# A change to a kernel

A Trainium2 kernel in raw Bass. Each change is traced through the code before it is run; then its result is given, and at the end why.

## The inputs

From the reference program:

~~~python
kernel_name = 'mk_flamingo_gated_d1_seqx_r4_47a221'
~~~

The reference program's inputs, by name, type and shape:

~~~text
x: float32 [8, 512, 256]
ctx_1024: float32 [8, 512, 256]
mask_Bx1x1xS2_ff0: float32 [8, 1, 1, 512]
g_xattn: float32 [1]
g_ffn: float32 [1]
L0_xattn_cq_w: float32 [256, 256]
L0_xattn_cq_b: float32 [256]
L0_xattn_ck_w: float32 [256, 256]
L0_xattn_ck_b: float32 [256]
L0_xattn_cv_w: float32 [256, 256]
L0_xattn_cv_b: float32 [256]
L0_xattn_co_w: float32 [256, 256]
L0_xattn_co_b: float32 [256]
L0_xattn_co_g: float32 [256]
L0_xattn_co_be: float32 [256]
L0_xattn_sq_w: float32 [256, 256]
L0_xattn_sq_b: float32 [256]
L0_xattn_sk_w: float32 [256, 256]
L0_xattn_sk_b: float32 [256]
L0_xattn_sv_w: float32 [256, 256]
L0_xattn_sv_b: float32 [256]
L0_xattn_so_w: float32 [256, 256]
L0_xattn_so_b: float32 [256]
L0_xattn_so_g: float32 [256]
L0_xattn_so_be: float32 [256]
L0_xattn_fi_w: float32 [256, 1024]
L0_xattn_fi_b: float32 [1024]
L0_xattn_fo_w: float32 [1024, 256]
L0_xattn_fo_b: float32 [256]
L0_xattn_fo_g: float32 [256]
L0_xattn_fo_be: float32 [256]
L0_ffn_rms_weight: float32 [256]
L0_ffn_gate_w: float32 [8, 256]
L0_ffn_w1: float32 [8, 896, 256]
L0_ffn_w2: float32 [8, 256, 896]
L0_ffn_w3: float32 [8, 896, 256]
~~~

## The kernel

This version passes the check below. Parts that the changes do not touch are left out, as marked.

~~~python
import concourse.bass as bass
from concourse import mybir
from contextlib import ExitStack
F32 = mybir.dt.float32
F32R = mybir.dt.float32r
BF16 = mybir.dt.bfloat16
U32 = mybir.dt.uint32
I32 = mybir.dt.int32
ALU = mybir.AluOpType
ACT = mybir.ActivationFunctionType
AX = mybir.AxisListType
P = 128
B, S, D = 8, 512, 256
H, DH = 16, 16
F = 1024
I = 896
NE = 8
QT = S // P
KD = D // P
KF = F // P
NP_ = H // 2
G = 4
NG = H // G
# ... lines 24 to 29 left out
GR = GT * P
T = B * S
STEPS = (2 * T + NE * (GR - 1)) // GR
STEPS += STEPS % 2
# ... lines 34 to 40 stand in the diff
BLOCK = 64
# ... lines 42 to 59 stand in the diff
    name = name.strip("<>")
    return name[:-1] if name[-1].isdigit() else name
def present(name, before, after, after2):
    if name.startswith("<"):
        return bool(before)
    if name.startswith(">>"):
        if not after2:
            return False
        return after2[0] or kind_of(name) not in ("ctx", "norm")
# ... lines 69 to 91 left out
def positive(count):
    return not isinstance(count, int) or count > 0
def split_products(hi_l, lo_l, hi_r, lo_r):
    return [(hi_l, hi_r), (hi_l, lo_r), (lo_l, hi_r)]
def attention_phase(nc, ctx, A, scratch):
    sb = lambda name, shape, dt=F32: ctx.enter_context(nc.sbuf_tensor(name, shape, dt))
    sem = lambda name: ctx.enter_context(nc.semaphore(name))
    ident = A["ident"]
# ... lines 100 to 103 left out
    col_of = lambda l, what, mt: cols[:, 6 * l + 2 * what + mt:6 * l + 2 * what + mt + 1]
    K, V, O = 1, 2, 3
    neg_half = sb("neg_half", [P, QT])
# ... lines 107 to 113 stand in the diff
            nc.sbuf_tensor("mask_hi", [B + 1, S], F32R) as mask_hi, \
            nc.sbuf_tensor("mask_lo", [B + 1, S], F32R) as mask_lo, \
            nc.psum_tensor("folded", [P, 2, D], F32) as folded, \
            nc.semaphore("weights_in") as weights_in, nc.semaphore("hi_made") as hi_made, \
            nc.semaphore("cleared") as cleared, nc.semaphore("spread") as spread, \
            nc.semaphore("fold_mm") as fold_mm, nc.semaphore("mask_raw_in") as mask_raw_in, \
            nc.semaphore("mask_hi_made") as mask_hi_made, \
            nc.semaphore("mask_lo_made") as mask_lo_made, \
            nc.semaphore("mask_zero") as mask_zero, nc.semaphore("ones_made") as ones_made, \
            nc.semaphore("mask_kept") as mask_kept, nc.Block() as block:
        @block.sync
        def _(sp):
# ... lines 126 to 132 left out
            sp.dma_start(scratch["masks"][0], mask_hi[:, :].bitcast(F32)).then_inc(mask_kept, 16)
            sp.wait_ge(mask_lo_made, 1)
            sp.dma_start(scratch["masks"][1], mask_lo[:, :].bitcast(F32)).then_inc(mask_kept, 16)
            sp.wait_ge(weights_in, 16 * (2 + len(ATTN_ROWS)))
            sp.wait_ge(mask_kept, 32)
        @block.vector
# ... lines 139 to 145 stand in the diff
            for row in (32, 96):
                dve.memset(qst[row:row + 32, :, :, :].bitcast(F32), 1.0)
            dve.wait_ge(mask_raw_in, 16)
            dve.tensor_scalar(mask_hi[:, :], mask_raw[:, :], 1 / SCALE, None, ALU.mult) \
# ... lines 150 to 155 left out
            for l in range(2):
                for k in range(KD):
                    dve.tensor_copy(v_bias[:, KD * l + k], col_of(l, 2, k).to_broadcast([P, P])) \
                        .then_inc(spread, 1)
# ... lines 160 to 169 left out
        def _(pe):
            pe.wait_ge(spread, 2 * KD)
            for l in range(2):
                for k in range(KD):
                    ins = pe.matmul(folded[:, l], v_bias[:, KD * l + k], w_raw[:, 4 * l + O, k],
                                    start=k == 0, stop=k == KD - 1)
            ins.then_inc(fold_mm, 1)
        @block.gpsimd
        def _(pool):
            pool.memset(kst[32:64, :, :, :].bitcast(F32), 1.0).then_inc(ones_made, 1)
            pool.wait_ge(ones_made, 1)
            pool.memset(kst[96:128, :, :, :].bitcast(F32), 1.0).then_inc(ones_made, 1)
            pool.wait_ge(ones_made, 2)
            for j in range(1, 8, 2):
                pool.wait_ge(hi_made, j + 1)
                pool.tensor_tensor(w_lo[:, j], w_raw[:, j], w_hi[:, j].bitcast(F32), ALU.subtract)
    parts = sb("parts", [P, 2, 2, S], F32R)
    staged = sb("staged", [P, STAGES, S])
    probs = A["spare"]
    a_hi = sb("a_hi", [P, KD, S], F32R)
    a_lo = sb("a_lo", [P, KD, S], F32R)
    ctx_hi = sb("ctx_hi", [P, KD, S], F32R)
# ... lines 192 to 204 stand in the diff
    var_eps = sb("var_eps", [P, 2, QT])
    rstd = sb("rstd", [P, 2, QT])
    settled = sb("settled", [P, 1])
    rden = sb("rden", [P, QT, G])
    ps = ctx.enter_context(nc.psum_tensor("ps", [P, 8, S], F32))
    SCORE, MAXIMA, OUT, MISC = 0, SCORE_BANKS, SCORE_BANKS + MAX_BANKS, SCORE_BANKS + MAX_BANKS + 1
    x_in, ctx_in, mask_in = sem("x_in"), sem("ctx_in"), sem("mask_in")
    x_stats, x_aggr, x_var, x_root, x_normed = (sem("x_" + n) for n in LN_STEPS)
    tr_ctx, ctx_up, ctx_hi_made, ctx_lo_made = (
        sem(n) for n in ("tr_ctx", "ctx_up", "ctx_hi_made", "ctx_lo_made"))
    tr_in, in_up, in_hi_made, in_lo_made = (
        sem(n) for n in ("tr_in", "in_up", "in_hi_made", "in_lo_made"))
    qk_mm, qk_up, qk_hi_made, qk_lo_made = (
        sem(n) for n in ("qk_mm", "qk_up", "qk_hi_made", "qk_lo_made"))
    tb_mm, tb_up, c_hi_made, c_lo_made = (
        sem(n) for n in ("tb_mm", "tb_up", "c_hi_made", "c_lo_made"))
# ... lines 221 to 228 stand in the diff
                                          ("ev_made", "at_tr", "rden_made", "at_norm"))
    o_mm, sum_made = sem("o_mm"), sem("sum_made")
    res_made, gain_made, shift_made, stored = (
        sem(n) for n in ("res_made", "gain_made", "shift_made", "stored"))
    t_stats, t_aggr, t_var, t_root, t_normed = (sem("t_" + n) for n in LN_STEPS)
# ... lines 234 to 258 left out
    def max_bank(m, par):
        return MAXIMA + (m + par * 64) % MAX_BANKS
# ... lines 261 to 265 left out
    def max_place(m):
        return m // 16, m // 8 % 2, m // 2 % 4, m % 2
    with nc.Block() as block:
# ... lines 269 to 280 stand in the diff
                    sp.wait_ge(tr_ctx, b * KD)
                sp.dma_start(ctx_tok[:, :, :], A["ctx"][b]).then_inc(ctx_in, 16)
            def load_mask(u, par, cross, b):
# ... lines 284 to 288 left out
                src = scratch["masks"][:, which:which + 1, :] if isinstance(which, int) \
                    else scratch["masks"][:, bass.ds(which, 1), :]
                for half in range(2):
                    row = BLOCK * half + MASK_ROW
                    sp.dma_start(kst[row:row + 2, par, :, :].bitcast(F32),
                                 src.to_broadcast([2, NP_, S])).then_inc(mask_in, 16)
# ... lines 295 to 300 left out
            def load_stack(u, par, kq, mt):
# ... lines 302 to 304 left out
                for slot, part in enumerate(STACKED[kq]):
                    src = scratch["parts"][kq, mt, part].rearrange("(a h d) n -> h d a n", a=4, h=2)
                    for half in range(2):
                        row = BLOCK * half + DH * slot
# ... lines 309 to 324 stand in the diff
                    .then_inc(stored, 16)
            def start(now, after):
# ... lines 327 to 332 stand in the diff
                    for kq in range(2):
# ... lines 334 to 367 stand in the diff
                sp.dma_start(A["fo_raw"], A["fo_w"]).then_inc(A["gelu_weights_in"], 16)
                store(u, *now)
            run(sp, start, period, end)
            sp.wait_ge(stored, 16 * 2 * B)
        @block.gpsimd
        def _(pool):
            def spread_row(name):
                return rows[name][:, :].unsqueeze(1).to_broadcast([P, QT, D])
            def root(n, var, done, count):
                pool.wait_ge(var, count)
                pool.tensor_tensor(rstd[:, n], var_eps[:, n], neg_half[:, :], ALU.pow) \
                    .then_inc(done, 1)
                pool.wait_ge(done, count)
            def split(hi, lo, stage, up, hi_made, lo_made, count):
                pool.wait_ge(up, count)
                pool.tensor_copy(hi, staged[:, stage]).then_inc(hi_made, 1)
                pool.wait_ge(hi_made, count)
                pool.tensor_tensor(lo, staged[:, stage], hi.bitcast(F32), ALU.subtract) \
                    .then_inc(lo_made, 1)
            def item(name, stage, u, cross, b):
# ... lines 388 to 404 left out
                          qk_lo_made, u * 4 + 2 * n + what + 1)
                elif kind == "tb":
                    if positive(2 * u):
# ... lines 408 to 439 stand in the diff
                        pool.tensor_scalar(sum_tok[:, qt], sum_tok[:, qt], mv[:, 1, qt, 0:1],
                                           rstd[:, 1, qt:qt + 1], ALU.subtract, ALU.mult) \
                            .then_inc(t_normed, 1)
                    pool.wait_ge(t_normed, u * QT + QT)
                    pool.tensor_tensor(sum_tok[:, :, :], sum_tok[:, :, :],
                                       spread_row("co_g" if cross else "so_g"), ALU.mult) \
                        .then_inc(gain_made, 1)
                    pool.wait_ge(gain_made, u + 1)
                    pool.tensor_tensor(sum_tok[:, :, :], sum_tok[:, :, :],
                                       spread_row("co_be" if cross else "so_be"), ALU.add) \
# ... lines 450 to 457 stand in the diff
                        item(name, places.get(name), 0, *now)
            def period(u, par, now, before, after, after2):
                places = {name: stage for slot in period_banks(before, after, after2)
                          for name, _, stage in slot}
                for name in POOL_ITEMS:
                    if present(name, before, after, after2):
# ... lines 464 to 481 left out
        def _(act):
            held = {}
            def up(ready, done, count, bank, stage, name, u, b, bias=None):
                act.wait_ge(ready, count)
# ... lines 486 to 488 left out
                if bias is None:
                    act.activation(staged[:, stage], ps[:, bank], ACT.Copy).then_inc(done, 1)
# ... lines 491 to 493 left out
            def item(name, bank, stage, u, cross, b, par):
# ... lines 495 to 502 left out
                elif kind in ("k", "q"):
                    what = "kq".index(kind)
                    up(qk_mm, qk_up, u * 4 + 2 * n + what + 1, bank, stage, name, u, b,
                       col_of(0 if cross else 1, what, n))
                elif kind == "v":
                    act.wait_ge(v_mm, u * 2 + n + 1)
# ... lines 509 to 519 stand in the diff
                    if name[0] == ">":
                        item(name[1:], bank, stage, 1, *after, 1)
                    else:
                        item(name, bank, stage, 0, *now, 0)
            def outputs(u, g):
                act.wait_ge(pv_mm, u * (NG * QT) + QT * g + QT)
                act.activation(ev[:, :], ps[:, OUT], ACT.Copy).then_inc(ev_made, 1)
# ... lines 527 to 531 left out
            def period(u, par, now, before, after, after2):
                banks = period_banks(before, after, after2)
                last = [(in_lo_made, (u + 2) * KD)] if after else []
                held.update({n: list(last) for n in range(STAGES)})
                late = []
                for s in range(SLOTS):
                    for half in range(2):
                        e = 2 * s + half
                        act.wait_ge(score_mm, u * 64 + e + 1)
                        if positive(u * (NG * QT) + (e - 8) // 4 + 1):
                            act.wait_ge(pv_mm, u * (NG * QT) + (e - 8) // 4 + 1)
                        act.activation(probs[:, e % 8], ps[:, score_bank(e, par)], ACT.Exp,
                                       scale=SCALE).then_inc(exp_made, 1)
                        if half == 0:
# ... lines 546 to 549 left out
                            late = []
                    if s % 8 == 1 and (s > 8 or before):
                        outputs(u if s > 8 else u - 1, (s // 8 - 1) % NG)
                    late = banks[s]
# ... lines 554 to 559 left out
        def _(dve):
            def item(name, bank, u, cross, b, par):
                kind, n = kind_of(name), int(name[-1])
                bank += MISC
                if kind == "at":
                    dve.wait_ge(at_tr, u * NG + n + 1)
                    src = ps[:, bank].rearrange("p (q j d) -> p q j d", q=QT, j=G)
                    if positive(u * NG + n):
                        dve.wait_ge(at_norm, u * NG + n)
                    dve.reciprocal(rden[:, :, :], src[:, :, :, DH]).then_inc(rden_made, 1)
                    dve.wait_ge(rden_made, u * NG + n + 1)
                    dve.tensor_tensor(
# ... lines 572 to 574 left out
                        ALU.mult).then_inc(at_norm, 1)
                elif kind == "o":
                    dve.wait_ge(o_mm, u * 2 + n + 1)
                    if n == 0:
                        dve.wait_ge(res_made, u + 1)
                        if positive(u):
# ... lines 581 to 590 stand in the diff
                    dve.bn_aggr(mv[:, n, qt], stats[:, n, qt]).then_inc(s_aggr, 1)
# ... lines 592 to 605 stand in the diff
                    dve.wait_ge(nz_made, u * NG + g - 1)
# ... lines 607 to 622 stand in the diff
                for s in range(SLOTS):
                    for name, bank, _ in late:
                        item(name.strip("<>"), bank, *whose(name, u, now, before, after, after2),
                             1 - par if name[0] in "<>" else par)
                    late = [n for n in banks[s] if kind_of(n[0]) in ("at", "o")]
                    for m in (2 * s + LEAD, 2 * s + LEAD + 1):
                        if m < 64:
# ... lines 630 to 639 stand in the diff
            taken = {n: [] for n in range(MISC_BANKS)}
            def frees(name, u, b):
                kind, n = kind_of(name), int(name[-1])
                return {"ctx": lambda: (ctx_up, b * KD + n + 1),
                        "in": lambda: (in_up, u * KD + n + 1),
                        "tb": lambda: (tb_up, u * KD + n + 1),
# ... lines 646 to 652 stand in the diff
                for qt in range(QT):
                    ins = pe.transpose(ps[:, bank, qt * P:(qt + 1) * P],
                                       src[:, qt, mt * P:(mt + 1) * P], ident[:, :])
                return ins
            def product(out, left, right):
                terms = [t for ls, rs in zip(left, right) for t in split_products(*ls, *rs)]
                for n, (l_, r_) in enumerate(terms):
                    ins = pe.matmul(out, l_, r_, start=n == 0, stop=n == len(terms) - 1)
                return ins
            def item(name, place, u, cross, b):
                for s, count in taken[place]:
                    pe.wait_ge(s, count)
# ... lines 665 to 669 left out
                key_side = (ctx_hi, ctx_lo) if cross else (a_hi, a_lo)
                if kind == "ctx":
                    pe.wait_ge(ctx_in, b * 16 + 16)
                    turn(bank, ctx_tok, n).then_inc(tr_ctx, 1)
                elif kind == "in":
                    if cross:
# ... lines 676 to 682 stand in the diff
                        pe.wait_ge(in_lo_made, u * KD + KD)
                        if cross:
                            pe.wait_ge(ctx_lo_made, b * KD + KD)
# ... lines 686 to 688 left out
                elif kind == "v":
                    for t in range(2):
                        c = slice((2 * n + t) * P, (2 * n + t + 1) * P)
                        ins = product(ps[:, bank, t * D:(t + 1) * D],
# ... lines 693 to 704 stand in the diff
                        ins = pe.transpose(ps[:, bank, qt * P:(qt + 1) * P],
                                           ev[:, qt * P:(qt + 1) * P], ident[:, :])
                    ins.then_inc(at_tr, 1)
                elif kind == "tb":
                    pe.wait_ge(at_norm, u * NG + 2 * n + 2)
                    turn(bank, at_tok, 0).then_inc(tb_mm, 1)
                elif kind == "o":
                    if n == 0:
                        pe.wait_ge(c_lo_made, u * KD + KD)
                    for t in range(2):
                        c = slice((2 * n + t) * P, (2 * n + t + 1) * P)
                        ins = product(ps[:, bank, t * D:(t + 1) * D],
                                      [(c_hi[:, k, c], c_lo[:, k, c]) for k in range(KD)],
                                      [w(O, k, slice(0, D)) for k in range(KD)])
                    ins.then_inc(o_mm, 1)
            def maximum(u, m, par):
                g, i, qt, half = max_place(m)
                pair = 2 * g + i
# ... lines 723 to 725 left out
                    if m == 0:
                        pe.wait_ge(mask_in, 32 * u + 32)
                before = last_in_bank(m, par, MAX_BANKS)
# ... lines 729 to 736 stand in the diff
                before = last_in_bank(e, par, SCORE_BANKS)
                if positive(u * 64 + before + 1):
                    pe.wait_ge(exp_made, u * 64 + before + 1)
                block = slice(BLOCK * half, BLOCK * half + SCORE_ROWS)
                pe.matmul(ps[:, score_bank(e, par)], kst[block, par, pair, kt * P:(kt + 1) * P],
                          qst[block, par, pair, :], start=True, stop=True).then_inc(score_mm, 1)
            def values(u, g, kt, par):
                pe.wait_ge(exp_made, u * 64 + 16 * g + 4 * kt + 4)
                if kt == 0:
                    if positive(u * NG + g):
                        pe.wait_ge(ev_made, u * NG + g)
                    if g == 0:
                        pe.wait_ge(v_made, u * 2 + 2)
                for j in range(G):
                    ins = pe.matmul(ps[32 * j:32 * j + 32, OUT], vaug[:, par, kt, G * g + j],
                                    probs[:, (4 * kt + j) % 8], start=kt == 0, stop=kt == QT - 1,
                                    tile_position=(0, 32 * j))
                ins.then_inc(pv_mm, 1)
            def start(now, after):
                for name, place, _ in start_banks():
                    if name[0] == ">":
                        item(name[1:], place, 1, *after)
                    else:
                        item(name, place, 0, *now)
                    for m in START_MAXIMA.get(name, ()):
                        maximum(0, m, 0)
            def end(u, now):
                values(u, NG - 1, QT - 1, u % 2)
# ... lines 765 to 775 stand in the diff
                    g, kt, i = s // 8, s // 2 % 4, s % 2
                    if s % 8 == 0:
                        pe.wait_ge(nm_in, 64 * (u * NG + g + 1))
                    for half in range(2):
                        score(u, 2 * s + half, par)
                    for m in (2 * s + LEAD, 2 * s + LEAD + 1):
# ... lines 782 to 793 left out
def gelu_phase(nc, ctx, A, scratch):
    sb = lambda name, shape, dt=F32: ctx.enter_context(nc.sbuf_tensor(name, shape, dt))
    sem = lambda name: ctx.enter_context(nc.semaphore(name))
    ident, topv, slots, tanh_g = A["ident"], A["topv"], A["slots"], A["tanh_g"]
# ... lines 798 to 807 left out
    before = sb("before", [P, P], BF16)
# ... lines 809 to 811 left out
    with nc.sbuf_tensor("gate_raw", [P, KD, NE], F32) as gate_raw, \
            nc.sbuf_tensor("g_raw", [P, 2], F32) as g_raw, \
            nc.semaphore("weights_in") as weights_in, \
            nc.semaphore("hi_made") as hi_made, \
            nc.semaphore("lo_made") as lo_made, \
            nc.semaphore("ones_made") as ones_made, \
            nc.semaphore("iota_made") as iota_made, \
            nc.semaphore("tanh_made") as tanh_made, \
# ... lines 820 to 859 left out
    resid = sb("g_resid", [P, 2, QT, D])
    x_tok = sb("gx_tok", [P, 2, QT, D])
# ... lines 862 to 871 left out
    stats = sb("g_stats", [P, 3, QT, 6])
    mv = sb("g_mv", [P, 3, QT, 2])
    var_eps = sb("g_var_eps", [P, 3, QT])
    rstd = sb("g_rstd", [P, 3, QT])
# ... lines 876 to 883 left out
    place = sb("place", [P, QT, NE])
# ... lines 885 to 888 left out
    ps = ctx.enter_context(nc.psum_tensor("ps_g", [P, 8, S], F32))
    FI, FO, MISC = 0, 2, 6
    BANK = {"hn0": 6, "hn1": 7, "lg": 6, "in0": 7, "rank": 6, "in1": 7}
    x2_in, x_in = [sem("x2_in0"), sem("x2_in1")], [sem("gx_in0"), sem("gx_in1")]
    tr_in, a_hi_made, a_lo_made = sem("g_tr_in"), sem("a_hi_made"), sem("a_lo_made")
    res_made = sem("g_res_made")
# ... lines 895 to 897 left out
    sum_made = sem("g_sum_made")
    s_stats, s_aggr, s_var, s_root, s_normed = (sem("s_" + n) for n in LN_STEPS)
# ... lines 900 to 905 left out
    stored = sem("g_stored")
# ... lines 907 to 923 left out
    with nc.Block() as block:
# ... lines 925 to 945 left out
        def _(pool):
# ... lines 947 to 950 left out
            def row(name):
# ... lines 952 to 1021 left out
        def _(dve):
# ... lines 1023 to 1031 left out
            def moments(n, src, in_stats, in_aggr, count):
                for qt in range(QT):
                    dve.bn_stats(stats[:, n, qt], src[:, qt]).then_inc(in_stats, 1)
                dve.wait_ge(in_stats, count * QT)
                dve.tensor_copy(settled[:, :], stats[:, n, 0, 0:1])
                for qt in range(QT):
                    dve.bn_aggr(mv[:, n, qt], stats[:, n, qt]).then_inc(in_aggr, 1)
                dve.wait_ge(in_aggr, count * QT)
# ... lines 1040 to 1191 left out
            def turn(bank, src, mt):
                for qt in range(QT):
                    ins = pe.transpose(ps[:, bank, qt * P:(qt + 1) * P],
                                       src[:, qt, mt * P:(mt + 1) * P], ident[:, :])
                return ins
# ... lines 1197 to 1269 left out
def expert_phase(nc, ctx, A, scratch):
    sb = lambda name, shape, dt=F32: ctx.enter_context(nc.sbuf_tensor(name, shape, dt))
    sem = lambda name: ctx.enter_context(nc.semaphore(name))
    ident, experts, running = A["ident"], A["experts"], A["running"]
# ... lines 1274 to 1278 left out
    ps = ctx.enter_context(nc.psum_tensor("ps_e", [P, 8, 512], F32))
    with nc.sbuf_tensor("steps_f", [P, STEPS], F32) as steps_f, \
# ... lines 1281 to 1297 left out
        def _(dve):
# ... lines 1299 to 1323 left out
            expert, begun, spare, inside, row = (found[:, m] for m in range(5))
# ... lines 1325 to 1372 left out
    x_in = [sem("x_in0"), sem("x_in1")]
# ... lines 1374 to 1394 left out
    with nc.Block() as block:
# ... lines 1396 to 1500 left out
        def _(pe):
            def turn_rows(i, n, k, mt):
# ... lines 1503 to 1506 left out
                for t in range(GT):
                    ins = pe.transpose(ps[:, 7, t * P:(t + 1) * P],
                                       x_raw[:, k, t, mt * P:(mt + 1) * P], ident[:, :])
                ins.then_inc(xt_mm, 1)
            def up(n, k, it):
# ... lines 1512 to 1514 left out
                for c in range(2):
# ... lines 1516 to 1521 left out
                    for m, (left, right) in enumerate(terms):
                        ins = pe.matmul(ps[:, 2 * slot + c, 0:GR], left, right, start=m == 0,
                                        stop=m == len(terms) - 1)
                    ins.then_inc(up_mm, 1)
            def down(n, k, it):
# ... lines 1527 to 1532 left out
                for t in range(GT):
# ... lines 1534 to 1536 left out
                    for m, (left, right) in enumerate(terms):
                        ins = pe.matmul(ps[:, 4 + t, 0:D], left, right, start=it == 0 and m == 0,
# ... lines 1539 to 1557 left out
def combine_phase(nc, ctx, A, scratch, out):
    sb = lambda name, shape, dt=F32: ctx.enter_context(nc.sbuf_tensor(name, shape, dt))
    sem = lambda name: ctx.enter_context(nc.semaphore(name))
# ... lines 1561 to 1567 left out
    gap_made, exp_made, share_made, sum_made, out_sent = (
        sem(n) for n in ("gap_made", "share_exp", "share_made", "sum_made", "out_sent"))
    with nc.Block() as block:
# ... lines 1571 to 1598 left out
        def _(dve):
# ... lines 1600 to 1611 left out
            for b in range(B):
# ... lines 1613 to 1615 left out
                for s in range(2):
                    if s:
                        dve.wait_ge(sum_made, QT * (2 * b + 1))
                    for qt in range(QT):
                        n = QT * b + qt
                        dve.scalar_tensor_tensor(res[:, k, qt], picked[:, k, s, qt],
                                                 share[:, 2 + s, n:n + 1], res[:, k, qt],
                                                 ALU.mult, ALU.add).then_inc(sum_made, 1)
def build(nc, A, out):
    with ExitStack() as ctx:
        sb = lambda name, shape, dt=F32: ctx.enter_context(nc.sbuf_tensor(name, shape, dt))
        A["ident"] = sb("ident", [P, P])
# ... lines 1628 to 1630 left out
        A["gelu_weights_in"] = ctx.enter_context(nc.semaphore("gelu_weights_in"))
# ... lines 1632 to 1638 left out
        xs = nc.dram_tensor("xs", [NE * CAP, D], F32).ap()
        eo = nc.dram_tensor("eo", [STEPS * GR, D], F32).ap()
        res = nc.dram_tensor("res", [B, P, QT, D], F32).ap()
# ... lines 1642 to 1650 stand in the diff
                ident = A["ident"]
                pool.memset(ident[:, :], 0.0).then_inc(ident_zero, 1)
                pool.wait_ge(ident_zero, 1)
                pool.affine_select(out=ident[:, :], in_=ident[:, :], compare_op=ALU.not_equal,
# ... lines 1655 to 1663 left out
def kernel(**inputs):
# ... lines 1665 to 1668 left out
    arrays, A = {}, {}
    def give(name, a):
        a = np.ascontiguousarray(a)
        arrays["in_" + name] = a
        A[name] = nc.dram_tensor("in_" + name, a.shape, mybir.dt.from_np(a.dtype),
# ... lines 1674 to 1701 left out
~~~

## The check

Each version is built for the chip and then run in the instruction-level simulator with its race detector on. The run must end, and the outputs must be finite and agree with the reference within bounds. A version can fail by a data race, a semaphore race, a deadlock, NaN or inf, wrong values, a read of memory that it has not written, or a refusal by the build. The simulator fills memory that was never written with NaN and refuses most reads of bytes that still belong to an earlier tile.

## Change 1, to the kernel above

~~~diff
--- before.py
+++ after.py
@@ -34,7 +34,7 @@
 CAP = T + GR
 SCORE_BANKS, MAX_BANKS, MISC_BANKS = 3, 2, 2
 SLOTS = NG * 2 * QT
-LEAD = 28
+LEAD = 36
 ATTN_ROWS = ["co_b", "co_g", "co_be", "so_b", "so_g", "so_be"]
 GELU_ROWS = ["fo_b", "fo_g", "fo_be", "rms"]
 LN_STEPS = ("stats", "aggr", "var", "root", "normed")
@@ -42,18 +42,17 @@
 MASK_ROW, MAX_ROW = 3 * DH, 3 * DH + 2
 MAX_ROWS, SCORE_ROWS = MASK_ROW + 2, MAX_ROW + 2
 STACKED = ((0, 1, 0), (0, 0, 1))
-PERIOD_ITEMS = {2: [">k0"], 3: ["<at3"], 4: ["nm1"], 5: [">q0"], 6: ["<tb1"], 8: ["<o0"],
-                10: ["<o1"], 11: ["at0"], 12: ["nm2"], 13: [">k1"], 15: [">q1"], 17: [">v0"],
-                19: ["at1"], 20: ["nm3"], 21: [">v1"], 22: ["tb0"], 24: [">>ctx0"],
-                25: [">>ctx1"], 27: ["at2"], 28: [">nm0"], 29: [">>in0"], 30: [">>in1"]}
+PERIOD_ITEMS = {0: [">k0"], 2: [">q0"], 4: ["<at3"], 6: ["<tb1"], 8: [">k1"], 10: [">q1"],
+                12: ["<o0"], 14: ["<o1"], 16: ["at0", ">>ctx0"], 18: [">v0"], 20: ["at1", ">>ctx1"],
+                22: ["tb0", ">>in0"], 24: [">v1"], 26: [">>in1"], 28: ["at2"]}
 START_ITEMS = ["ctx0", "ctx1", "in0", "in1", "k0", "q0", "k1", "q1", "v0", "v1", ">ctx0", ">ctx1",
-               ">in0", ">in1", "nm0"]
-START_MAXIMA = {">ctx1": range(0, 16), ">in1": range(16, 20), "nm0": range(20, LEAD)}
+               ">in0", ">in1"]
+START_MAXIMA = {">ctx1": range(0, 16), ">in1": range(16, LEAD)}
 END_ITEMS = ["at3", "tb1", "o0", "o1"]
 STAGED = ("ctx", "in", "k", "q", "tb")
-POOL_ITEMS = ["nz1", ">k0", ">q0", "<tb1", "nz2", ">resid", "<finish", "nz3", ">k1", ">q1",
-              ">>norm", "tb0", ">nz0", ">>ctx0", ">>ctx1", ">>in0", ">>in1"]
-STAGES = 3
+POOL_ITEMS = [">k0", ">q0", ">>norm", "<tb1", ">k1", ">q1", ">>ctx0", "<finish", ">>ctx1", "tb0",
+              ">>in0", ">>in1", ">>resid"]
+STAGES, KEPT = 3, 4
 POOL_LO, DVE_LO = (2, 3, 4, 5), (0, 1, 6, 7)
 ROUTE_STEPS = 24
 def kind_of(name):
@@ -107,7 +106,8 @@
     kst = sb("kst", [P, 2, NP_, S], F32R)
     qst = sb("qst", [P, 2, NP_, S], F32R)
     vaug = sb("vaug", [P, 2, QT, H, 2 * DH])
-    nz = sb("nz", [P, 2, QT, 32])
+    nz = sb("nz", [P, QT * 32])
+    nzt = sb("nzt", [P, 2, QT * 32])
     with nc.sbuf_tensor("w_raw", [P, 8, KD, D], F32) as w_raw, \
             nc.sbuf_tensor("v_bias", [P, 2 * KD, P], F32) as v_bias, \
             nc.sbuf_tensor("mask_raw", [B + 1, S], F32) as mask_raw, \
@@ -139,7 +139,7 @@
         def _(dve):
             dve.memset(mask_raw[:, :], 0.0).then_inc(mask_zero, 1)
             dve.memset(neg_half[:, :], -0.5)
-            dve.memset(nz[:, :, :, :], 0.0)
+            dve.memset(nz[:, :], 0.0)
             dve.memset(vaug[:, :, :, :, :], 0.0).then_inc(cleared, 1)
             dve.wait_ge(cleared, 1)
             dve.memset(vaug[:, :, :, :, DH:DH + 1], 1.0)
@@ -192,13 +192,11 @@
     ctx_lo = sb("ctx_lo", [P, KD, S], F32R)
     c_hi = sb("c_hi", [P, KD, S], F32R)
     c_lo = sb("c_lo", [P, KD, S], F32R)
-    x_tok = sb("x_tok", [P, QT, D])
+    x_tok = sb("x_tok", [P, KEPT, QT, D])
     ctx_tok = sb("ctx_tok", [P, QT, D])
-    resid = sb("resid", [P, 2, QT, D])
     at_tok = sb("at_tok", [P, QT, P])
     sum_tok = sb("sum_tok", [P, QT, D])
     ev = sb("ev", [P, S])
-    nm = sb("nm", [8, 2, S], F32R)
     nraw = sb("nraw", [P, 2, QT, 2, 2])
     stats = sb("stats", [P, 2, QT, 6])
     mv = sb("mv", [P, 2, QT, 2])
@@ -221,8 +219,8 @@
     k_out, q_out, k_in, q_in = (sem(n) for n in ("k_out", "q_out", "k_in", "q_in"))
     v_mm, v_made = sem("v_mm"), sem("v_made")
     max_mm, max_made = sem("max_mm"), sem("max_made")
-    nz_hi_made, nz_made, nm_tr, nm_up, nm_in = (
-        sem(n) for n in ("nz_hi_made", "nz_made", "nm_tr", "nm_up", "nm_in"))
+    nz_hi_made, nz_made, nz_turned, nm_out, nm_in = (
+        sem(n) for n in ("nz_hi_made", "nz_made", "nz_turned", "nm_out", "nm_in"))
     score_mm, exp_made = sem("score_mm"), sem("exp_made")
     pv_mm = sem("pv_mm")
     ev_made, at_tr, rden_made, at_norm = (sem(n) for n in
@@ -269,12 +267,13 @@
         @block.sync
         def _(sp):
             def load_x(u, cross, b):
-                if positive(u):
-                    sp.wait_ge(res_made, u)
-                    sp.wait_ge(tr_in, u * KD)
+                if u:
+                    sp.wait_ge(x_in, 16 * u)
+                if u >= KEPT:
+                    sp.wait_ge(sum_made, 2 * (u - KEPT + 1))
                 if not cross:
-                    sp.wait_ge(stored, 16 * (u - 2))
-                sp.dma_start(x_tok[:, :, :], A["x"][b] if cross else scratch["x1"][b]) \
+                    sp.wait_ge(stored, 16 * ((b if b < 3 else 2 * b - 2) + 1))
+                sp.dma_start(x_tok[:, u % KEPT], A["x"][b] if cross else scratch["x1"][b]) \
                     .then_inc(x_in, 16)
             def load_ctx(b):
                 if positive(b * KD):
@@ -309,16 +308,23 @@
                         sp.dma_start(
                             (kst, qst)[kq][row:row + DH, par, 4 * mt:4 * mt + 4, :].bitcast(F32),
                             src[half]).then_inc((k_in, q_in)[kq], 16)
+            def keep_maxima(u, g):
+                sp.wait_ge(nz_turned, u * NG + g + 1)
+                if positive(u * NG + g - 1):
+                    sp.wait_ge(nm_in, 64 * (u * NG + g - 1))
+                sp.dma_start(scratch["maxima"][g % 2], nzt[:, g % 2, :]).then_inc(nm_out, 16)
             def load_maxima(u, par, g):
-                sp.wait_ge(nm_up, u * NG + g + 1)
+                sp.wait_ge(nm_out, 16 * (u * NG + g + 1))
                 if positive(u * NG + g):
                     sp.wait_ge(nm_in, 64 * (u * NG + g))
+                src = scratch["maxima"][g % 2].rearrange("(b z h i t) n -> z h i t b n", b=4, z=4,
+                                                              h=2, i=2)[0]
                 for half in range(2):
                     row = BLOCK * half + MAX_ROW
                     for i in range(2):
-                        r = 4 * half + 2 * i
-                        sp.dma_start(qst[row:row + 2, par, 2 * g + i, :].bitcast(F32),
-                                     nm[r:r + 2, g % 2, :].bitcast(F32)).then_inc(nm_in, 16)
+                        sp.dma_start(qst[row:row + 2, par, 2 * g + i, :]
+                                     .rearrange("p (b n) -> p b n", b=4).bitcast(F32),
+                                     src[half, i]).then_inc(nm_in, 16)
             def store(u, cross, b):
                 sp.wait_ge(shift_made, u + 1)
                 sp.dma_start(scratch["x1" if cross else "x2"][b], sum_tok[:, :, :]) \
@@ -327,6 +333,7 @@
                 load_x(0, *now)
                 load_ctx(0)
                 load_mask(0, 0, *now)
+                load_x(1, *after)
                 for mt in range(2):
                     for kq in range(2):
                         keep_parts(0, kq, mt)
@@ -334,34 +341,43 @@
                         load_stack(0, 0, kq, mt)
                     if mt == 0:
                         load_ctx(1)
-                        load_x(1, *after)
-                load_maxima(0, 0, 0)
+                for g in range(2):
+                    keep_maxima(0, g)
+                    load_maxima(0, 0, g)
             def period(u, par, now, before, after, after2):
-                if after2 and after2[0]:
-                    load_ctx(after2[1])
+                late = after2 and not after2[0] and before and before[1] == after2[1]
+                if after2:
+                    if after2[0]:
+                        load_ctx(after2[1])
+                    if not late:
+                        load_x(u + 2, *after2)
                 if after:
                     load_mask(u + 1, 1 - par, *after)
                     keep_parts(u + 1, 0, 0)
-                load_maxima(u, par, 1)
-                if after:
                     keep_parts(u + 1, 1, 0)
                     load_stack(u + 1, 1 - par, 0, 0)
+                keep_maxima(u, 2)
+                if after:
                     load_stack(u + 1, 1 - par, 1, 0)
-                if after2 and after2[0]:
-                    load_x(u + 2, *after2)
                 load_maxima(u, par, 2)
                 if after:
                     keep_parts(u + 1, 0, 1)
                     keep_parts(u + 1, 1, 1)
                     load_stack(u + 1, 1 - par, 0, 1)
+                keep_maxima(u, 3)
+                if after:
                     load_stack(u + 1, 1 - par, 1, 1)
+                load_maxima(u, par, 3)
+                if after:
+                    keep_maxima(u + 1, 0)
                 if before:
                     store(u - 1, *before)
-                load_maxima(u, par, 3)
-                if after2 and not after2[0]:
+                if late:
                     load_x(u + 2, *after2)
                 if after:
                     load_maxima(u + 1, 1 - par, 0)
+                    keep_maxima(u + 1, 1)
+                    load_maxima(u + 1, 1 - par, 1)
             def end(u, now):
                 sp.wait_ge(pv_mm, 2 * B * NG * QT)
                 sp.dma_start(A["fi_raw"], A["fi_w"]).then_inc(A["gelu_weights_in"], 16)
@@ -408,32 +424,17 @@
                         pool.wait_ge(o_mm, 2 * u)
                     split(c_hi[:, n], c_lo[:, n], stage, tb_up, c_hi_made, c_lo_made,
                           u * KD + n + 1)
-                elif kind == "nz":
-                    pool.wait_ge(max_made, u * 64 + 16 * n + 16)
-                    if positive(u * NG + n - 1):
-                        pool.wait_ge(nm_tr, u * NG + n - 1)
-                    place = nz[:, n % 2, :, 0:8].rearrange("p q (h i t) -> p q h i t", h=2, i=2)
-                    pool.tensor_copy(place[:, :, :, :, 0].bitcast(F32R), nraw[:, n % 2]) \
-                        .then_inc(nz_hi_made, 1)
-                    pool.wait_ge(nz_hi_made, u * NG + n + 1)
-                    pool.tensor_tensor(place[:, :, :, :, 1].bitcast(F32R), nraw[:, n % 2],
-                                       place[:, :, :, :, 0], ALU.subtract).then_inc(nz_made, 1)
                 elif kind == "norm":
                     root(0, x_var, x_root, b + 1)
                     for qt in range(QT):
-                        pool.tensor_scalar(x_tok[:, qt], x_tok[:, qt], mv[:, 0, qt, 0:1],
-                                           rstd[:, 0, qt:qt + 1], ALU.subtract, ALU.mult) \
-                            .then_inc(x_normed, 1)
+                        x = x_tok[:, u % KEPT, qt]
+                        pool.tensor_scalar(x, x, mv[:, 0, qt, 0:1], rstd[:, 0, qt:qt + 1],
+                                           ALU.subtract, ALU.mult).then_inc(x_normed, 1)
                 elif kind == "resid":
-                    if cross:
-                        pool.wait_ge(x_normed, b * QT + QT)
-                    else:
-                        pool.wait_ge(x_in, u * 16 + 16)
-                    if positive(u * 2 - 2):
-                        pool.wait_ge(sum_made, u * 2 - 2)
-                    pool.tensor_tensor(
-                        resid[:, u % 2], x_tok[:, :, :],
-                        spread_row("co_b" if cross else "so_b"), ALU.add).then_inc(res_made, 1)
+                    pool.wait_ge(tr_in, u * KD + KD)
+                    x = x_tok[:, u % KEPT]
+                    pool.tensor_tensor(x, x, spread_row("co_b" if cross else "so_b"), ALU.add) \
+                        .then_inc(res_made, 1)
                 elif kind == "finish":
                     root(1, t_var, t_root, u + 1)
                     for qt in range(QT):
@@ -450,8 +451,8 @@
                         .then_inc(shift_made, 1)
             def start(now, after):
                 places = {name: stage for name, _, stage in start_banks()}
-                for name in ("norm", "resid", "ctx0", "ctx1", "in0", "in1", "k0", "q0", ">norm",
-                             "k1", "q1", ">ctx0", ">ctx1", "nz0", ">in0", ">in1"):
+                for name in ("norm", "ctx0", "ctx1", "in0", "in1", "k0", "q0", "k1", "q1", ">norm",
+                             "resid", ">ctx0", ">ctx1", ">in0", ">in1", ">resid"):
                     if name[0] == ">":
                         item(name.strip(">"), places.get(name), 1, *after)
                     else:
@@ -509,11 +510,6 @@
                     act.activation(vaug[:, par, 2 * n:2 * n + 2, :, 0:DH],
                                    ps[:, bank].rearrange("p (t h d) -> p t h d", t=2, d=DH),
                                    ACT.Copy).then_inc(v_made, 1)
-                elif kind == "nm":
-                    act.wait_ge(nm_tr, u * NG + n + 1)
-                    if positive(u * NG + n - 1):
-                        act.wait_ge(nm_in, 64 * (u * NG + n - 1))
-                    act.activation(nm[0:8, n % 2], ps[0:8, bank], ACT.Copy).then_inc(nm_up, 1)
             def start(now, after):
                 held.update({n: [] for n in range(STAGES)})
                 for name, bank, stage in start_banks():
@@ -581,10 +577,11 @@
                             dve.wait_ge(stored, u * 16)
                     dve.tensor_tensor(sum_tok[:, 2 * n:2 * n + 2],
                                       ps[:, bank].rearrange("p (t d) -> p t d", t=2),
-                                      resid[:, par, 2 * n:2 * n + 2], ALU.add).then_inc(sum_made, 1)
-            def moments(n, src, s_stats, s_aggr, s_var, count):
-                for qt in range(QT):
-                    dve.bn_stats(stats[:, n, qt], src[:, qt]).then_inc(s_stats, 1)
+                                      x_tok[:, u % KEPT, 2 * n:2 * n + 2], ALU.add) \
+                        .then_inc(sum_made, 1)
+            def spread(n, src, s_stats, qt):
+                dve.bn_stats(stats[:, n, qt], src[:, qt]).then_inc(s_stats, 1)
+            def gather(n, s_stats, s_aggr, s_var, count):
                 dve.wait_ge(s_stats, count * QT + QT)
                 dve.tensor_copy(settled[:, :], stats[:, n, 0, 0:1])
                 for qt in range(QT):
@@ -592,14 +589,28 @@
                 dve.wait_ge(s_aggr, count * QT + QT)
                 dve.tensor_scalar(var_eps[:, n], mv[:, n, :, 1], LN_EPS, None, ALU.add) \
                     .then_inc(s_var, 1)
-            def x_moments(u, b):
-                dve.wait_ge(x_in, u * 16 + 16)
-                if positive(b):
-                    dve.wait_ge(x_normed, b * QT)
-                moments(0, x_tok, x_stats, x_aggr, x_var, b)
-            def sum_moments(u):
-                dve.wait_ge(sum_made, u * 2 + 2)
-                moments(1, sum_tok, t_stats, t_aggr, t_var, u)
+            def x_moments(step, u, b):
+                if step == 0:
+                    dve.wait_ge(x_in, u * 16 + 16)
+                    if positive(b):
+                        dve.wait_ge(x_aggr, b * QT)
+                if step < QT:
+                    spread(0, x_tok[:, u % KEPT], x_stats, step)
+                else:
+                    if positive(b):
+                        dve.wait_ge(x_normed, b * QT)
+                    gather(0, x_stats, x_aggr, x_var, b)
+            def sum_moments(step, u):
+                if step == 0:
+                    dve.wait_ge(sum_made, u * 2 + 2)
+                    if u:
+                        dve.wait_ge(t_aggr, u * QT)
+                if step < QT:
+                    spread(1, sum_tok, t_stats, step)
+                else:
+                    if u:
+                        dve.wait_ge(t_normed, u * QT)
+                    gather(1, t_stats, t_aggr, t_var, u)
             def reduce_max(u, m, par):
                 g, i, qt, half = max_place(m)
                 if m % 16 == 0 and positive(u * NG + g - 1):
@@ -607,16 +618,37 @@
                 dve.wait_ge(max_mm, u * 64 + m + 1)
                 dve.tensor_reduce(nraw[:, g % 2, qt, half, i:i + 1], ps[:, max_bank(m, par)], AX.X,
                                   ALU.max, negate=True).then_inc(max_made, 1)
+                if m % 16 == 15:
+                    turn_max(u, g)
+            def turn_max(u, g):
+                n = u * NG + g
+                dve.wait_ge(max_made, u * 64 + 16 * g + 16)
+                if n:
+                    dve.wait_ge(nz_turned, n)
+                place = nz[:, :].rearrange("p (q w) -> p q w", w=32)[:, :, 0:8] \
+                    .rearrange("p q (h i t) -> p q h i t", h=2, i=2)
+                dve.tensor_copy(place[:, :, :, :, 0].bitcast(F32R), nraw[:, g % 2]) \
+                    .then_inc(nz_hi_made, 1)
+                dve.wait_ge(nz_hi_made, n + 1)
+                dve.tensor_tensor(place[:, :, :, :, 1].bitcast(F32R), nraw[:, g % 2],
+                                  place[:, :, :, :, 0], ALU.subtract).then_inc(nz_made, 1)
+                dve.wait_ge(nz_made, n + 1)
+                if n > 1:
+                    dve.wait_ge(nm_out, 16 * (n - 1))
+                dve.transpose(nzt[:, g % 2, :].rearrange("p (r q) -> p q r", q=QT),
+                              nz[:, :].rearrange("p (q w) -> p q w", q=QT)).then_inc(nz_turned, 1)
             def start(now, after):
-                x_moments(0, 0)
-                x_moments(1, 1)
+                for b in range(2):
+                    for step in range(QT + 1):
+                        x_moments(step, b, b)
                 for m in range(LEAD):
                     reduce_max(0, m, 0)
             def end(u, now):
                 for name, bank, _ in end_banks():
                     if kind_of(name) in ("at", "o"):
                         item(name, bank, u, *now, u % 2)
-                sum_moments(u)
+                for step in range(QT + 1):
+                    sum_moments(step, u)
             def period(u, par, now, before, after, after2):
                 banks = period_banks(before, after, after2)
                 late = []
@@ -630,10 +662,10 @@
                             reduce_max(u, m, par)
                         elif after:
                             reduce_max(u + 1, m - 64, 1 - par)
-                    if before and s == 12:
-                        sum_moments(u - 1)
-                    if after2 and after2[0] and s == 18:
-                        x_moments(u + 2, after2[1])
+                    if before and 16 <= s <= 16 + QT:
+                        sum_moments(s - 16, u - 1)
+                    if after2 and after2[0] and 4 <= s <= 4 + QT:
+                        x_moments(s - 4, u + 2, after2[1])
             run(dve, start, period, end)
         @block.tensor
         def _(pe):
@@ -646,7 +678,6 @@
                         "k": lambda: (qk_up, u * 4 + 2 * n + 1),
                         "q": lambda: (qk_up, u * 4 + 2 * n + 2),
                         "v": lambda: (v_made, u * 2 + n + 1),
-                        "nm": lambda: (nm_up, u * NG + n + 1),
                         "at": lambda: (at_norm, u * NG + n + 1),
                         "o": lambda: (sum_made, u * 2 + n + 1)}[kind]()
             def turn(bank, src, mt):
@@ -676,7 +707,7 @@
                         pe.wait_ge(x_normed, b * QT + QT)
                     else:
                         pe.wait_ge(x_in, u * 16 + 16)
-                    turn(bank, x_tok, n).then_inc(tr_in, 1)
+                    turn(bank, x_tok[:, u % KEPT], n).then_inc(tr_in, 1)
                 elif kind in ("k", "q"):
                     side = key_side if kind == "k" else (a_hi, a_lo)
                     if n == 0:
@@ -693,12 +724,6 @@
                                       [(key_side[0][:, k, c], key_side[1][:, k, c]) for k in range(KD)],
                                       [w(V, k, slice(0, D)) for k in range(KD)])
                     ins.then_inc(v_mm, 1)
-                elif kind == "nm":
-                    pe.wait_ge(nz_made, u * NG + n + 1)
-                    for qt in range(QT):
-                        ins = pe.matmul(ps[0:32, bank, qt * P:(qt + 1) * P], nz[:, n % 2, qt],
-                                        ident[:, :], start=True, stop=True, tile_position=(0, 0))
-                    ins.then_inc(nm_tr, 1)
                 elif kind == "at":
                     pe.wait_ge(ev_made, u * NG + n + 1)
                     for qt in range(QT):
@@ -729,8 +754,9 @@
                 if positive(u * 64 + before + 1):
                     pe.wait_ge(max_made, u * 64 + before + 1)
                 block = slice(BLOCK * half, BLOCK * half + MAX_ROWS)
-                pe.matmul(ps[:, max_bank(m, par)], qst[block, par, pair, qt * P:(qt + 1) * P],
-                          kst[block, par, pair, :], start=True, stop=True).then_inc(max_mm, 1)
+                queries = qst[block, par, pair, :].rearrange("p (n q) -> p q n", q=QT)
+                pe.matmul(ps[:, max_bank(m, par)], queries[:, qt], kst[block, par, pair, :],
+                          start=True, stop=True).then_inc(max_mm, 1)
             def score(u, e, par):
                 g, kt, i, half = e // 16, e // 4 % 4, e // 2 % 2, e % 2
                 pair = 2 * g + i
@@ -765,11 +791,9 @@
                 for name, place, _ in end_banks():
                     item(name, place, u, *now)
             def period(u, par, now, before, after, after2):
-                last = [(nm_up, u * NG + 1)]
+                last = [(at_norm, u * NG - 1)] if before else []
                 if after:
                     last.append((in_up, (u + 2) * KD))
-                else:
-                    last.append((at_norm, u * NG - 1))
                 taken.update({n: list(last) for n in range(MISC_BANKS)})
                 banks = period_banks(before, after, after2)
                 for s in range(SLOTS):
@@ -1642,9 +1666,10 @@
         x2 = nc.dram_tensor("x2", [B, P, QT, D], F32).ap()
         x1 = nc.dram_tensor("x1", [B, P, QT, D], F32).ap()
         parts = nc.dram_tensor("parts_kept", [2, KD, 2, P, S], F32).ap()
+        maxima = nc.dram_tensor("maxima", [2, P, QT * 32], F32).ap()
         masks = nc.dram_tensor("masks", [2, B + 1, S], F32).ap()
         scratch = {"x1": x1, "x2": x2, "xs": xs, "eo": eo, "res": res, "parts": parts,
-                   "masks": masks}
+                   "masks": masks, "maxima": maxima}
         with nc.semaphore("ident_zero") as ident_zero, nc.Block() as block:
             @block.gpsimd
             def _(pool):
~~~

### Trace

1. The hunks in order.
   - LEAD goes from 28 to 36. PERIOD_ITEMS, START_ITEMS, START_MAXIMA and POOL_ITEMS are re-timed, `nm` and `nz` leave the item lists, and KEPT = 4 is new.
   - `nz` becomes [P,128] and `nzt` [P,2,128] is new. `x_tok` gains four slots, and `resid` and `nm` go.
   - Semaphores `nm_tr` and `nm_up` become `nz_turned` and `nm_out`.
   - SP: `load_x` gets new waits, `keep_maxima` is new, `load_maxima` reads DRAM, and the period order changes.
   - Pool: `nz` is removed, and `norm` and `resid` work in place in `x_tok`.
   - ACT loses `nm`.
   - DVE: stepwise moments, plus `turn_max` with a 32x32 transpose.
   - PE: `nm` is removed, the `maximum` queries are strided, and `last` changes.
   - DRAM gains `maxima` [2,128,128].

2. Space. `x_tok` grows from 4 KiB to 16 KiB per partition and `resid` (8 KiB) goes. `nm` (4 KiB) goes. `nz` shrinks from 1 KiB to 512 B and `nzt` adds 1 KiB. Net: +12 -8 -4 +0.5 = +0.5 KiB. The total cannot be formed from the printed lines, so the sum is skipped.

3. Layout of the maxima. The new `maximum` takes `qst[...].rearrange("p (n q) -> p q n", q=QT)[:, qt]`, so output partition n of block qt is query 4n+qt. `nraw[p, g%2, qt, half, i]` is then the maximum of query 4p+qt. `nz` column is qt*32+w, with w = 4*half+2*i+t. The DVE transposes 32x32 blocks: the input view "p (q w) -> p q w" is read as a stream of four blocks, and within partition block b, block q, out[32b+r', q, c] = in[32b+c, q, r']. The output view `nzt "p (r q) -> p q r"` puts block q, element c at free position 4c+q. So nzt[32b+w, 4c+q] = nz[32b+c, 32q+w], the maximum of query 4(32b+c)+q = 128b+(4c+q). Row w of partition block b therefore holds queries 128b..128b+127 in order.

4. The readback. `rearrange("(b z h i t) n -> z h i t b n", b=4, z=4, h=2, i=2)[0]`: 128 = 4*4*2*2*t gives t = 2. Partition = 32b+8z+4h+2i+t, and z = 0 leaves w = 4h+2i+t, matching step 3. `src[half, i]` is [t=2, b=4, n=128], and the destination `qst[row:row+2, ...]` as "p (b n)" is [2,4,128]. Shapes match, and the hi and lo rows land at MAX_ROW and MAX_ROW+1. `rearrange` then `.bitcast(F32)` keeps 4-byte size. Queries 128b+n are in natural order, as `score` reads them.

5. Is the transpose legal in fp32 with a 3-D pattern and a strided output? The Trainium skill's VectorE page says DVE transposes only 32x32 blocks, SBUF to SBUF, and sets out no dtype limit. Does `nz` read as F32 after F32R writes matter? The tile is F32 and the `.bitcast(F32R)` writes are 4 bytes. Columns 8..31 of each block are zero from the memset in the setup block, so the transpose reads only written bytes. The DMA stores all 128 rows of `nzt`, all written by the full transpose. The low part: `tensor_tensor` subtracts the rounded hi from `nraw`, as before.

6. The PE operand of `maximum` has step 4 in F32R, stationary, 128 columns. The skill's FWL limit concerns speed only. `MAX_ROWS` = 50 rows at partition 0 or 64 is unchanged. MAX_ROW = 50, so rows 50..51 lie outside what the maxima read, and the maxima products do not race with `load_maxima` on bytes.

7. `turn_max` semaphores. After m = 15 of group g: `max_made` >= 64u+16g+16, which this engine has already issued. `nz_turned >= n` covers the WAR of `nz` against the prior transpose. With n = 0 it is skipped. What if u is symbolic? `run` has its body left out; `load_x` uses plain `if u:` and `u >= KEPT`, and `x_tok[:, u % KEPT]` as an index, where `positive` existed for non-integers. The passing code had `1 - par` and `par` passed separately, and `load_x` compared `positive(u)`. `isinstance(count, int)` and `bass.ds(which, 1)` in `load_mask` suggest a looped form once existed. `store` uses `scratch[...][b]`, and `after2[0]` is a Python bool. `end` passes `u % 2`. With `B` unrolled, `u` and `b` are ints; SP code contains the constant `2 * B * NG * QT`. The deciding lines of `run` are left out.

8. The `nraw` reuse. `reduce_max` at m%16 == 0 waits, by a line left out after `positive(u*NG + g - 1)`, on something; its context is probably `nz_made >= u*NG+g-1`, as the printed context line shows. For g = 0 of u = 0 the count is -1 and is skipped. For n = 2, it waits `nz_made` >= 1, so nz of n = 0 has finished reading slot 0. Good.

9. `nzt` slot reuse: `if n > 1: wait nm_out >= 16(n-1)`. For n = 2, nm_out >= 16, so the store of n = 0 has completed. Can store 1's partial increments fill it? `keep_maxima(n=1)` is issued only after `nm_in` waits when n-1 > 0; for n = 1, positive(0) is false. But SP order is keep 0, load 0, keep 1, and `load_maxima(0)` waits `nm_out >= 16` before keep 1 is issued. Later: keep n always follows load n-1, which waited 16n. In period, keep 2, load 2, keep 3, load 3, keep(u+1,0), load(u+1,0), keep 1, load 1. All alternate, so `nm_out` is unambiguous.

10. DRAM `maxima[g%2]`: keep n waits `nm_in >= 64(n-1)`, hence loads 0..n-2 complete, which covers slot n%2. Load n waits `nm_in >= 64n`, so each group of four DMAs is alone. Keep n's wait `64(n-1)` was already passed by load n-1. NG = 4 is even, so g%2 = n%2.

11. WAR of `qst` rows 50..51. `load_maxima(u+1, 1-par, 0)` overwrites rows read by scores of unit u-1. Before it, is there a wait on those scores? `store(u-1)` waits `shift_made`, which follows o of u-1, which follows all its scores; for u = 0 the slot is fresh. `keep_maxima(u+1,0)` sits before it. In the start, load (0,0,1) targets fresh rows. Load of group 1 now needs 64u+32 maxima. LEAD = 36 covers m < 36 before slot 0, so groups 0 and 1 are complete. Closed.

12. Maxima against the stacks. Maxima of u+1 begin in period u when 2s+36 >= 64, s = 14, and read kst/qst of 1-par, with k0 and q0 stacks for pairs 0..3. m 0..31 is g = 0,1, pairs 0..3, mt = 0. By slot 14, k0 (slot 0), q0 (slot 2) are made. Pair 4 begins at m = 32, slot 30; k1 and q1 at slots 8 and 10. SP order for mt 1: `keep_parts(u+1,·,1)` and the stack follow `load_maxima(u,par,2)`, whose maxima (m = 47) come at slot 5. Maxima for group 3, m = 63, come at slot 13. The k1 stack precedes keep 3; no cycle. Load (u,·,2) must land before slot 16.

13. SP then waits keep(u+1,0): m = 15 of u+1 at slot 21. `store(u-1)` waits finish of o1 (slot 14), with moments at slots 16..20. After it `late` load_x, then load(u+1,0). Then keep(u+1,1): m = 31 at slot 29. Within budget: the next period's slot 0 waits `nm_in >= 64(4(u+1)+1)`.

14. `load_x` in the start: x0 is u = 0, x1 waits `x_in >= 16`. For u+2 at the head of period u: wait `x_in >= 16(u+1)`; if u+2 >= 4, `sum_made >= 2(u-1)`, i.e. units 0..u-2. The slot (u+2)%4 belongs to unit u-2, complete at 2(u-1). Closed.

15. Non-cross loads wait `stored >= 16((b if b<3 else 2b-2)+1)`. The order of units must match. `late` is `before[1] == after2[1]` with `before` = unit u-1 cross b. If the order is c0,c1,c2,s0,c3,s1,c4,s2,..., cross b for b >= 3 is unit 4,6,8 = 2b-2: b = 3 gives 4; cross 0..2 gives 0..2. So s0 at 3, s1 at 5, s2 at 7, s3 at 9. For s1 (unit 5, loaded in period 3) `stored` >= 32, unit 1: stored in period 2. s2 in period 5 needs store 2. s3 (unit 9) in period 7 needs unit 4's store, made in period 5. At the tail c7 is unit 12, s5 is 13, s6 is 14, s7 is 15. s6 needs unit 10: period 12, fine. s7, period 13, needs unit 12, stored in period 13: `late`, before = c7 and after2 = s7, and it comes after `store(u-1)`. In period 1, after2 = s0 at unit 3, before = unit 0, c0, same b: `late` is true, store(0) precedes. The formula fits. Can `stored` be met ambiguously? `load_x` s0 waits 16 with store 0 only in flight. s1 in period 3 waits 32 with store 1 only possibly in flight (store 2 runs in period 3, after). Store 1's completion: store 1 and store 2 are both on `stored`; DVE waits `stored, u*16` before overwriting `sum_tok`, so store n+1 follows store n's completion. Closed.

16. `x_tok` in place. `resid` waits `tr_in >= 2u+2`, after PE read both halves. For a self unit, moments are not read. `norm` writes four slices, and `resid` follows; `tr_in` implies `x_normed` was waited by PE, with semaphore transitivity. The `o` reader waits `res_made >= u+1`. For the cross unit, norm(u) then needs `x_aggr` etc. via `x_var`. `x_in` for norm is covered through DVE. POOL order: `>>resid` after `>>in1`, in1 slot 26. Is it present? `present` on `>>resid`: kind "resid" is neither ctx nor norm, so true with `after2`. The Pool `item` for name without digit: `norm` printed style predates.

17. PE `last`: `taken` seeded with `at_norm >= 4u-1` when `before`. At2 of unit u-1 gives 4(u-1)+3 = 4u-1. Is at2 DVE-processed late? DVE resets `late=[]` per period, at2 at slot 28 is handled at slot 29. With `after`, `in_up >= (u+2)*2`: unit u+1's in1, done by slot 26 of period u-1. For u = 0: (0+2)*2 = 4, start. `v1` at slot 24 shares a bank and is not in `last`, but PE's own slot chain: at2 or in1 used that bank afterwards. Order v1 (24), in1 (26), at2 (28): the two banks end as in1 and at2 if they alternate, with v1 preceding at2 in its bank. Slot 16 holds two items and slot 20 two. Count: period items 18, `period_banks` left out. In the last period `after` is empty: items are <at3, <tb1, <o0, <o1, at0, at1, tb0, at2; entering unit 15 the previous period 14 has no `after2`, so no in1: v1 (24), at2 (28). `last` = at_norm >= 59 only. The bank holding v1 of unit 15 must have been evacuated: `v_made` after slot 24. The first items of period 15 are <at3 (slot 4) and <tb1 (slot 6). `values` for g = 0 waits `v_made >= 2u+2` before slot 4's work? values trail scores by about eight e, i.e. slot 4ish; SLOT 4's <at3 may take the v1 bank earlier or the at2 bank. ACT processed v1 long before: ACT's `late` order puts v1 copy at slot 25 of period 14, before any Exp of slots 26..31. PE's score wait `exp_made >= u*64 + before + 1`, before = e-3, so by slot 4 the Exp of period 15's e = 0 is awaited, after the v1 copy in ACT's FIFO. Closed.

18. Period 14, where `after` exists: `last` includes in_up >= 32 = unit 15's in1, which was in period 13's items. Good. ACT `held` uses `in_lo_made >= (u+2)*KD` likewise; for stages, tb0 (22) precedes in0 and in1, and the Pool order tb0, >>in0, >>in1 matches. But period 14 into 15: stage held by tb0 of unit 14 with no in1; `held` for u = 15 has `last = []` since `after` is empty. <tb1 of period 15 at slot 6 writes a stage that an item of period 14 used. Does Pool finish tb0's split? o0 at slot 12 waits `c_lo_made` only later. <tb1 is staged after slot 6; tb0's reader on Pool ran since slot 22. Is it ordered? Before the change tb0 at slot 22 was equally followed by `held = []` in the last period, with <tb1 at slot 6. Now the question is whether another chain orders it: the first Pool item behind `tb0` in period 15 is <tb1, which itself awaits ACT. Previously Pool `nz1` of period 15 came after it in the FIFO, and scores of group 1 awaited it; but <tb1 at slot 6 preceded group 1's scores at slot 8. Previously, though, Pool's nz0 of unit 15 (`>nz0`) followed tb0 in POOL_ITEMS, and group 0's scores wait `nm_in`, whose chain passed through `nz_made`. Each Exp of period 15 therefore followed Pool's tb0 reads. The new chain uses DVE `turn_max`, and Pool no longer takes part.

19. Does anything else order it? The stage rotation decides: three stages; period 14's staged items are >k0, >q0, <tb1, >k1, >q1, tb0 (no after2). That is six, so tb0 takes stage 2 if rotation runs over items in order; period 15's <tb1 takes stage 0 if the counter restarts, last used by >k1 of period 14. k1's `lo` split was made before `keep_parts` and q1 stacks, which the unit 15 maxima and scores await. So <tb1 at stage 0 is ordered; tb0 of period 15 takes stage 1, last used by q1, also ordered through q_in. `period_banks` is left out, but a natural restart clears the case.

20. In the middle periods `held` on `in_lo_made` covers in1, and everything earlier in Pool's order, ctx included. Period 0: the start ends with `>resid` after `>in1`. Fine.

21. DVE stepping. `stats[:,0]` WAR: step 0 waits `x_aggr >= 4b`; gather waits `x_normed >= 4b` before `mv`. POOL `norm` is third, while x moments run at slots 4..8 and PE turns in0 at slot 22. `sum_moments` at 16..20 needs o1 at 14, DVE'd at 15. Deadlock: Pool norm waits DVE slot 8; DVE at slot 8 waits max of m = 52, fine; <tb1 then follows norm on Pool, wanted by o0 at slot 12, and k1 at slot 8 likewise. PE's maxima up to 63 finish at slot 13, and up to slot 8 DVE waits for nothing that Pool does behind this norm. No cycle. Pool finish waits moments of slot 20, with DVE m up to 77, for which k1/q1 are not needed but k0, q0 are. >>ctx0 at slot 16 precedes finish in Pool; >>ctx1 at 20 follows. PE at slot 22 tb0 and in0 in Pool after finish: no reverse need.

22. Weighing. The layout, the semaphore counts and the tail waits close. The riskiest new access is the store/readback through `maxima`, closed by `sp.wait_ge(nm_out, 16 * (u * NG + g + 1))`. What remains is the strided `dve.transpose` and the unseen `run` and `period_banks`. The forecast is a pass.

Verdict before the run: it passes the check (chance of passing: 70 in 100).

### Result

The version passed the check. It also gave the right result on a Trainium2 chip.

## Why change 1 passed

A near version failed with a semaphore race:

~~~text
SemaphoreRace: DVE (I-6249) waits for semaphore $113 x_in >= 16, which can be met by SP (I-165) (incremented it to 16) and also by SP (I-169) (incremented it to 32): on hardware the wait may pass after either.
~~~

From that version to this one:

~~~diff
--- before.py
+++ after.py
@@ -268,4 +268,6 @@
         def _(sp):
             def load_x(u, cross, b):
+                if u:
+                    sp.wait_ge(x_in, 16 * u)
                 if u >= KEPT:
                     sp.wait_ge(sum_made, 2 * (u - KEPT + 1))
~~~

The easiest place to break was `x_in`. The old `load_x` issued a second load only after `sp.wait_ge(res_made, u)` and `sp.wait_ge(tr_in, u * KD)`, which could be met only once the previous load had landed and been used. With four `x_tok` slots those waits go, and `start` calls `load_x(1, *after)` soon after `load_x(0, *now)`. Separate slots protect the bytes but not the shared count.

In the near version nothing in `load_x(1)` waited for load 0. The message names two SP increments, to 16 and to 32, that can each meet the DVE wait for 16. I-165 and I-169 are likely loads 0 and 1, and the wait likely `dve.wait_ge(x_in, u * 16 + 16)` with u = 0. The added `if u: sp.wait_ge(x_in, 16 * u)` lets load u start only at a full count of 16u, so the next threshold has one source.

The rule comes from the message and from the Trainium skill's DMA page: a DMA's sixteen increments arrive separately, so two DMAs in flight on one semaphore can fill each other's count.

The trace in hindsight. The forecast was right. Step 14 decided the near version's place: it cites "x1 waits `x_in >= 16`", but never asks whether two loads in flight could meet one wait. It is also false where it says for u+2 "wait `x_in >= 16(u+1)`": the line gives 16(u+2), 32 for the load of unit 2 in period 0. Steps 9 and 15 asked that question of `nm_out` and `stored`. Steps 7, 17 and 19 rested on left-out lines, step 19 on a guessed stage rotation. Step 8 is false where it calls the wait in `reduce_max` a line left out: `dve.wait_ge(nz_made, u * NG + g - 1)` is printed in the kernel, and it is the wait that the step guessed. The pass settles the open doubts about building the strided `dve.transpose` and about `run`; the chip run gave the right result too.

To carry over. When a change gives a DMA target more slots and drops the waits that kept its loads apart, check that each load is still ordered after the full count of the one before on their shared semaphore, or after the waits for that count.
